# A change to a kernel

A Trainium2 kernel in Tile for eight cores. Each change is traced through the code before it is run; then its result is given, and at the end why.

## The inputs

From the reference program:

~~~python
kernel_name = 'mk_adj_preln_d2_adj_r2_79a6ce'
~~~

The reference program's inputs, by name, type and shape, before any split over the cores:

~~~text
x: bfloat16 [4096, 128]
adj: bfloat16 [4096, 4096]
L0_gnn_W0: bfloat16 [128, 128]
L0_gnn_b0: bfloat16 [128]
L0_gnn_W1: bfloat16 [128, 128]
L0_gnn_b1: bfloat16 [128]
L1_gnn_W: bfloat16 [128, 128]
L1_gnn_b: bfloat16 [128]
~~~

## The kernel

This version passes the check below.

~~~python
import numpy as np
import concourse.bass as bass
from concourse import mybir
from concourse.masks import make_identity
BF = mybir.dt.bfloat16
F32 = mybir.dt.float32
I32 = mybir.dt.int32
ALU = mybir.AluOpType
ACTF = mybir.ActivationFunctionType
AX = mybir.AxisListType.X
XY = mybir.AxisListType.XY
ET = mybir.EngineType
GROUPS = [list(range(8))]
N, E, P, R, T = 4096, 128, 128, 8, 4
OWN = N // R
W1 = 130
HO = 256
NW = 2 * W1
SCALE = 1.0 / float(E) ** 0.5
EPS = 1e-5
SAFE = 50.0
def input_shard_spec():
    row = ("core_a", "core_b", "hbm")
    return {"x": (row, None), "adj": (row, None)}
def kernel(tc, ins, outs):
    nc = tc.nc
    x, adj, out = ins["x"], ins["adj"], outs[0]
    V, S, PE, G, SP = nc.vector, nc.scalar, nc.tensor, nc.gpsimd, nc.sync
    with (
        tc.tile_pool(name="sb", bufs=1) as sb,
        tc.tile_pool(name="wk", bufs=4) as wk,
        tc.tile_pool(name="wx", bufs=3) as wx,
        tc.tile_pool(name="wm", bufs=7) as wm,
        tc.tile_pool(name="pa", bufs=2, space=bass.MemoryType.PSUM) as pa,
        tc.tile_pool(name="pt", bufs=2, space=bass.MemoryType.PSUM) as pt,
        tc.tile_pool(name="pg", bufs=1, space=bass.MemoryType.PSUM) as pg,
    ):
        hT = [[sb.tile([P, HO], BF, name=f"hT{l}{h}") for h in range(2)] for l in range(2)]
        nat = [[sb.tile([P, NW], BF, name=f"nat{l}{h}") for h in range(2)] for l in range(2)]
        hTall = [[sb.tile([P, R, HO], BF, name=f"hTall{l}{h}") for h in range(2)] for l in range(2)]
        natall = [[sb.tile([P, R, NW], BF, name=f"natall{l}{h}") for h in range(2)] for l in range(2)]
        hs = [sb.tile([P, 2 * E], BF, name=f"hs{h}") for h in range(2)]
        hsall = [sb.tile([P, R, 2 * E], BF, name=f"hsall{h}") for h in range(2)]
        res = [sb.tile([P, 2 * E], BF, name=f"res{h}") for h in range(2)]
        resall = [sb.tile([P, R, 2 * E], BF, name=f"resall{h}") for h in range(2)]
        fl = sb.tile([P, 2], F32, name="fl")
        fla = sb.tile([P, R, 2], F32, name="fla")
        fb = sb.tile([P, 2], F32, name="fb")
        fba = sb.tile([P, R, 2], F32, name="fba")
        fm = sb.tile([P, 2], F32, name="fm")
        fma = sb.tile([P, R, 2], F32, name="fma")
        shared = [t[:] for t in (*hTall[0], *hTall[1], *natall[0], *natall[1], *hsall, *resall, fla, fba, fma)]
        with (
            tc.collective(replica_groups=GROUPS, shared_outs=shared, sems=15) as cc,
            tc.manual_schedule(engines={ET.PE, ET.DVE, ET.Activation, ET.Pool, ET.SP}),
        ):
            free = list(cc.sems)
            def gather(dst, src):
                sem = free.pop(0)
                inc = cc.remote_dma_broadcast_einops(dst, src, remote_sem=sem, repeat="R p f -> S p R f")
                cc.wait_inc(sem, inc, acquire=[dst])
            def own_nat(l, t):
                return nat[l][t // 2][:, (t % 2) * W1:(t % 2) * W1 + E]
            x_sb = sb.tile([P, T, E], BF, name="x_sb")
            adjn = [sb.tile([P, T, 512], BF, name=f"adjn{r}") for r in range(R)]
            def load_adj(r):
                return SP.dma_start(out=adjn[r][:], in_=adj[:, r * 512:(r + 1) * 512].rearrange("(p t) j -> p t j", t=T))
            SP.dma_start(out=x_sb[:], in_=x[:, :].rearrange("(p t) e -> p t e", t=T))
            for r in range(3):
                load_adj(r)
            warm = sb.tile([P, 512], BF, name="warm")
            V.memset(warm[:], 0.0)
            ident = sb.tile([P, P], BF, name="ident")
            make_identity(nc, ident[:])
            mhalf = sb.tile([P, T], F32, name="mhalf")
            G.memset(mhalf[:], -0.5)
            for l in range(2):
                for h in range(2):
                    G.memset(nat[l][h][:].rearrange("p (t w) -> p t w", w=W1)[:, :, E:W1], 1.0)
            ones = sb.tile([P, P], BF, name="ones")
            G.memset(ones[:], 1.0)
            ones32 = sb.tile([P, P], F32, name="ones32")
            G.memset(ones32[:], 1.0)
            pw_ = pt.tile([P, 512], F32, name="tp")
            for _ in range(8):
                PE.matmul(pw_[:], lhsT=warm[:, 0:P], rhs=warm[:], start=True, stop=True, skip_group_check=True)
            mv = [wk.tile([P, 2, 2], F32, name="mv") for h in range(2)]
            rs = [wk.tile([P, 2], F32, name="rs") for h in range(2)]
            u0 = [wk.tile([P, E], F32, name="u") for t in range(T)]
            n2 = sb.tile([P, 8], F32, name="n2")
            sts = [wk.tile([P, 6], F32, name="st") for t in range(T)]
            def stats(t):
                V.bn_stats(sts[t][:], x_sb[:, t, :])
            def aggr(t):
                V.bn_aggr(mv[t // 2][:, t % 2, :], sts[t][:])
            def rstd(h):
                V.tensor_scalar(rs[h][:], mv[h][:, :, 1], EPS, None, op0=ALU.add)
                G.tensor_tensor(rs[h][:], rs[h][:], mhalf[:, 0:2], op=ALU.pow)
            def hT_own(h, ev):
                ph = pa.tile([P, 1024], BF, name="att")
                for k in range(2):
                    PE.transpose(ph[:, k * P:(k + 1) * P], own_nat(0, 2 * h + k), ident[:])
                e = ev(hT[0][h][:], ph[:, 0:HO])
                gather(hTall[0][h][:], hT[0][h][:])
                return e
            adjT = [sb.tile([P, 2, T, OWN], BF, name=f"adjT{q}") for q in range(4)]
            mskT = [sb.tile([P, 2, T, OWN], BF, name=f"mskT{q}") for q in range(4)]
            def transpose_half(r, tp, ev, early=False):
                    q, r2 = divmod(r, 2)
                    ps = pa.tile([P, 1024], BF, name="att") if early else pt.tile([P, 1024], BF, name="tp")
                    for t2 in range(2):
                        for t in range(T):
                            src = adjn[r][:, t, :].rearrange("p (c s) -> p s c", s=T)[:, 2 * tp + t2, :]
                            PE.transpose(ps[:, t2 * 512 + t * P:t2 * 512 + (t + 1) * P], src, ident[:])
                    o = adjT[q][:, r2, 2 * tp:2 * tp + 2, :].rearrange("p t i -> p (t i)")
                    return lambda: ev(o, ps[:])
            def masks(r, halves=(0, 1)):
                q, r2 = divmod(r, 2)
                for tp in halves:
                    o = adjT[q][:, r2, 2 * tp:2 * tp + 2, :].rearrange("p t i -> p (t i)")
                    V.tensor_scalar(mskT[q][:, r2, 2 * tp:2 * tp + 2, :].rearrange("p t i -> p (t i)"), o, 0.0, None, op0=ALU.is_gt)
            for t in range(3):
                stats(t)
            aggr(0)
            stats(3)
            aggr(1)
            rstd(0)
            aggr(2)
            aggr(3)
            rstd(1)
            for t in range(2):
                V.tensor_scalar(u0[t][:], x_sb[:, t, :], mv[0][:, t, 0:1], 0.0, op0=ALU.subtract, op1=ALU.max)
            nmr = wk.tile([P, 2], F32, name="nmr")
            for t in range(2):
                V.tensor_scalar(own_nat(0, t), u0[t][:], rs[0][:, t:t + 1], None, op0=ALU.mult)
            V.scalar_tensor_tensor(nmr[:], mv[1][:, :, 0], -1.0, rs[1][:], op0=ALU.mult, op1=ALU.mult)
            for t in range(2):
                S.activation(own_nat(0, 2 + t), x_sb[:, 2 + t, :], ACTF.Relu, bias=nmr[:, t:t + 1], scale=rs[1][:, t:t + 1])
            e0 = transpose_half(0, 0, V.tensor_copy)
            hT_own(0, V.tensor_copy)
            e0()
            e0 = transpose_half(0, 1, S.copy)
            last = hT_own(1, S.copy)
            e0()
            for h in range(2):
                gather(natall[0][h][:], nat[0][h][:])
            wn = sb.tile([P, 3, E], BF, name="wn")
            brow = sb.tile([1, 3, E], BF, name="brow")
            names = (("L0_gnn_W0", "L0_gnn_b0"), ("L0_gnn_W1", "L0_gnn_b1"), ("L1_gnn_W", "L1_gnn_b"))
            for r in range(3, R):
                d = load_adj(r)
                if r == 3:
                    tc.add_manual_dep(d.ins, last.ins.name, mybir.DependencyInfo(mybir.DependencyClass.Sync, mybir.DependencyReason.DATA), reason="exchange first")
                    for k, (w, b) in enumerate(names):
                        SP.dma_start(out=wn[:, k, :], in_=ins[w][:, :])
                        SP.dma_start(out=brow[:, k, :], in_=ins[b][:].unsqueeze(0))
            for h in range(2):
                G.tensor_tensor(n2[:, 4 + 2 * h:6 + 2 * h], rs[h][:], rs[h][:], op=ALU.mult)
                G.tensor_tensor(n2[:, 4 + 2 * h:6 + 2 * h], n2[:, 4 + 2 * h:6 + 2 * h], mv[h][:, :, 1], op=ALU.mult)
            G.tensor_scalar(n2[:, 4:8], n2[:, 4:8], float(E), None, op0=ALU.mult)
            nz = sb.tile([P, T], F32, name="nz")
            V.tensor_scalar(nz[:], adjn[0][:, :, 0], 0.0, None, op0=ALU.not_equal)
            V.tensor_reduce(fl[:, 0:1], nz[:], axis=AX, op=ALU.add)
            e0 = transpose_half(1, 0, V.tensor_copy, True)
            e1 = transpose_half(1, 1, S.copy, True)
            masks(0, (0,))
            e0()
            masks(0, (1,))
            e1()
            masks(1)
            WT = sb.tile([P, 3, E], BF, name="WT")
            bT = sb.tile([P, 3], F32, name="bT")
            ident32 = sb.tile([P, P], F32, name="ident32")
            bB = sb.tile([P, E], F32, name="bB")
            def weights():
                pw = pt.tile([P, 1024], BF, name="tp")
                for k in range(3):
                    PE.transpose(pw[:, k * E:(k + 1) * E], wn[:, k, :], ident[:])
                S.copy(WT[:].rearrange("p k e -> p (k e)"), pw[:, 0:3 * E])
                pb = pt.tile([P, 512], F32, name="tp")
                for k in range(3):
                    PE.matmul(pb[:, k:k + 1], lhsT=brow[0:1, k, :], rhs=ones[0:1, 0:1], start=True, stop=True, skip_group_check=True)
                PE.matmul(pb[:, 128:256], lhsT=ones[0:1, :], rhs=brow[0:1, 2, :], start=True, stop=True, skip_group_check=True)
                V.tensor_copy(bT[:], pb[:, 0:3])
                V.tensor_copy(bB[:], pb[:, 128:256])
                G.tensor_copy(ident32[:], ident[:])
            def own_sums(l, dst, ts):
                pS = pt.tile([P, 512], F32, name="tp")
                for t in ts:
                    PE.matmul(pS[:, 0:1], lhsT=own_nat(l, t), rhs=ones[:, 0:1], start=(t == ts[0]), stop=(t == ts[-1]), skip_group_check=True)
                V.tensor_copy(dst, pS[:, 0:1])
            bc = {}
            def counts():
                own_sums(0, fl[:, 1:2], range(T))
                gather(fla[:], fl[:])
            def bounds_a():
                V.memset(fb[:], 0.0)
                po = pt.tile([P, 512], F32, name="tp")
                for h in range(2):
                    PE.matmul(po[:, h * 256:(h + 1) * 256], lhsT=WT[:, 0, :], rhs=hT[0][h][:], start=True, stop=True, skip_group_check=True)
                bc["sq"] = sq = wk.tile([P, 512], BF, name="sq")
                S.activation(sq[:], po[:], ACTF.Square, bias=bT[:, 0:1])
            def bounds_b():
                pS = pt.tile([P, 512], F32, name="tp")
                for t in range(T):
                    PE.matmul(pS[:, t:t + 1], lhsT=bc["sq"][:, t * P:(t + 1) * P], rhs=ones[:, 0:1], start=True, stop=True, skip_group_check=True)
                V.tensor_copy(n2[:, 0:4], pS[:, 0:4])
                V.tensor_reduce(fb[:, 0:1], n2[:], axis=AX, op=ALU.max)
                gather(fba[:], fb[:])
            rk = nc.inline_tensor(np.repeat(np.arange(8, dtype=np.float32)[:, None] * OWN, P, 1), name="rkoff")
            pidf = sb.tile([P, 1], F32, name="pidf")
            iota_i = sb.tile([P, T], F32, name="iota_i")
            def rowids():
                pid = G.partition_id()
                G.dma_start(out=pidf[:], in_=rk[bass.ds(pid, 1), :].rearrange("o p -> p o"))
                G.iota(iota_i[:], pattern=[[1, T]], base=0, channel_multiplier=T, allow_small_or_imprecise_dtypes=True)
            alpha = sb.tile([P, T], F32, name="alpha")
            oma = sb.tile([P, T], F32, name="oma")
            dOma = sb.tile([P, T, P], BF, name="dOma")
            dAl = sb.tile([P, T, P], BF, name="dAl")
            nf = sb.tile([P, 1], F32, name="nf")
            gi = sb.tile([P, T], F32, name="gi")
            unsafe = sb.tile([1, 1], I32, name="unsafe")
            safe = sb.tile([1, 1], F32, name="safe")
            sc = sb.tile([P, 1], F32, name="sc")
            mg = sb.tile([P, 2], F32, name="mg")
            mm = sb.tile([1, 1], F32, name="mm")
            def mixing_a():
                V.tensor_reduce(mg[:, 1:2], fla[:, :, 0], axis=AX, op=ALU.add)
                means_a(0)
            def mixing_b():
                pn = pt.tile([P, 512], F32, name="tp")
                PE.matmul(pn[:, 0:1], lhsT=ones32[:], rhs=mg[:, 1:2], start=True, stop=True, skip_group_check=True)
                V.tensor_copy(nf[:], pn[:, 0:1])
                V.tensor_scalar(gi[:], iota_i[:], pidf[:], nf[:], op0=ALU.add, op1=ALU.is_ge)
                G.tensor_scalar(alpha[:], gi[:], 0.5, None, op0=ALU.mult)
                G.tensor_scalar(oma[:], gi[:], -0.5, 1.0, op0=ALU.mult, op1=ALU.add)
                for t in range(T):
                    G.tensor_scalar(dOma[:, t, :], ident[:], oma[:, t:t + 1], None, op0=ALU.mult)
                    G.tensor_scalar(dAl[:, t, :], ident[:], alpha[:, t:t + 1], None, op0=ALU.mult)
            def safety_a():
                V.tensor_reduce(mg[:, 0:1], fba[:, :, 0], axis=AX, op=ALU.max)
            def safety_b():
                pn = pt.tile([P, 512], F32, name="tp")
                PE.matmul(pn[0:1, 128:256], lhsT=mg[:, 0:1], rhs=ident32[:], start=True, stop=True, skip_group_check=True)
                V.tensor_reduce(mm[:], pn[0:1, 128:256], axis=AX, op=ALU.max)
                V.tensor_scalar(safe[:], mm[:], SAFE / SCALE, None, op0=ALU.is_le)
                G.tensor_scalar(unsafe[:], safe[:], -1.0, 1.0, op0=ALU.mult, op1=ALU.add)
            def safety_c():
                pn = pt.tile([P, 512], F32, name="tp")
                PE.matmul(pn[:, 0:1], lhsT=ones32[0:1, :], rhs=safe[0:1, 0:1], start=True, stop=True, skip_group_check=True)
                V.tensor_copy(sc[:], pn[:, 0:1])
            def guard(h):
                V.tensor_scalar(hTo[h][:], hT[1][h][:], sc[:], None, op0=ALU.mult)
            s8 = [sb.tile([P, 2], F32, name=f"s8{l}") for l in range(2)]
            Sbc = [sb.tile([P, E], F32, name=f"Sbc{l}") for l in range(2)]
            dS = [sb.tile([P, P], F32, name=f"dS{l}") for l in range(2)]
            def means_a(l):
                V.tensor_reduce(s8[l][:, 0:1], fla[:, :, 1] if l == 0 else fma[:], axis=AX if l == 0 else XY, op=ALU.add)
                V.tensor_scalar(dS[l][:], ident[:], s8[l][:, 0:1], None, op0=ALU.mult)
            def means_b(l):
                pS = pt.tile([P, 512], F32, name="tp")
                PE.matmul(pS[:, 0:P], lhsT=ones32[:], rhs=dS[l][:], start=True, stop=True, skip_group_check=True)
                V.tensor_scalar(Sbc[l][:], pS[:, 0:P], 0.5 / N, None, op0=ALU.mult)
            agg = [None, None]
            hTo = [sb.tile([P, HO], BF, name=f"hTo{h}") for h in range(2)]
            def att_exp(u):
                l, ih, chunks, msk, first, final = u["d"]
                ps = pa.tile([P, 1024], F32, name="att")
                for k, (r, tj) in enumerate(chunks):
                    PE.matmul(ps[:, k * 256:(k + 1) * 256], lhsT=hTall[l][tj // 2][:, r, (tj % 2) * P:(tj % 2 + 1) * P], rhs=hT[0][ih][:] if l == 0 else hTo[ih][:], start=True, stop=True, skip_group_check=True)
                u["ex"] = wx.tile([P, 1024], BF, name="ex")
                S.activation(u["ex"][:], ps[:], ACTF.Exp, scale=SCALE)
            def mul(u):
                l, ih, chunks, msk, first, final = u["d"]
                u["em"] = wm.tile([P, 1024], BF, name="em")
                pat = "p (a b i) -> p a b i" if len(msk.shape) == 4 else "p (a i) -> p a i"
                kw = dict(a=2, b=2) if len(msk.shape) == 4 else dict(a=4)
                V.tensor_tensor(u["em"][:].rearrange(pat, **kw), u["ex"][:].rearrange(pat, **kw), msk, op=ALU.mult)
            def agg_mm(u):
                l, ih, chunks, msk, first, final = u["d"]
                if first:
                    agg[ih] = pg.tile([P, 512], F32, name=f"agg{ih}")
                for k, (r, tj) in enumerate(chunks):
                    rhs = natall[l][tj // 2][:, r, (tj % 2) * W1:(tj % 2) * W1 + E + 1]
                    for t2 in range(2):
                        PE.matmul(agg[ih][:, t2 * 256:t2 * 256 + E + 1], lhsT=u["em"][:, k * 256 + t2 * P:k * 256 + (t2 + 1) * P], rhs=rhs, start=(first and k == 0 and t2 == 0), stop=(final and k == 3), skip_group_check=True)
            def rank_unit(l, ih, r, first, final):
                q, r2 = divmod(r, 2)
                return {"d": (l, ih, [(r, t) for t in range(T)], mskT[q][:, r2, :, ih * 256:(ih + 1) * 256], first, final)}
            def pair_unit(l, ih, q, jh, first, final):
                return {"d": (l, ih, [(2 * q + r2, 2 * jh + k) for r2 in range(2) for k in range(2)], mskT[q][:, :, 2 * jh:2 * jh + 2, ih * 256:(ih + 1) * 256], first, final)}
            def stream(units, lag, now, mid, post):
                masked = done = 0
                for n, u in enumerate(units):
                    att_exp(u)
                    for f in mid[n]:
                        f()
                    while masked < n + (n in now):
                        mul(units[masked])
                        masked += 1
                    while done < masked and done <= n - lag(done):
                        agg_mm(units[done])
                        done += 1
                    for f in post[n]:
                        f()
                for k in range(masked, len(units)):
                    mul(units[k])
                for k in range(done, len(units)):
                    agg_mm(units[k])
            zz = sb.tile([P, T], F32, name="zz")
            za = sb.tile([P, T], F32, name="za")
            Gx = sb.tile([P, T, E], F32, name="Gx")
            x1 = sb.tile([P, T, E], F32, name="x1")
            x1b = sb.tile([P, T, E], F32, name="x1b")
            def sums_of(h):
                return agg[h][:].rearrange("p (t w) -> p t w", w=256)[:, :, E]
            def ratio(c, h, first):
                hsl = slice(2 * h, 2 * h + 2)
                den = wk.tile([P, 2], F32, name="den")
                c["ra"] = wk.tile([P, 2], F32, name="ra")
                V.tensor_scalar(den[:], sums_of(h), 0.5, None, op0=ALU.max)
                if first:
                    V.tensor_scalar(zz[:, hsl], sums_of(h), 0.0, None, op0=ALU.is_equal)
                V.reciprocal(c["ra"][:], den[:])
                if not first:
                    V.tensor_tensor(c["ra"][:], alpha[:, hsl], c["ra"][:], op=ALU.mult)
            def chain0(h):
                c = {}
                def s1():
                    pv = c["pv"] = pt.tile([P, 512], F32, name="tp")
                    for k in range(2):
                        t = 2 * h + k
                        PE.matmul(pv[:, k * P:(k + 1) * P], lhsT=own_nat(0, t), rhs=dOma[:, t, :], start=(k == 0), stop=False, skip_group_check=True)
                    ratio(c, h, True)
                    for k in range(2):
                        t = 2 * h + k
                        U = wk.tile([P, E], BF, name="U")
                        dra = wk.tile([P, P], BF, name="dra")
                        V.scalar_tensor_tensor(U[:], Sbc[0][:], zz[:, t:t + 1], agg[h][:, k * 256:k * 256 + E], op0=ALU.mult, op1=ALU.add)
                        V.tensor_scalar(dra[:], dAl[:, t, :], c["ra"][:, k:k + 1], None, op0=ALU.mult)
                        c[k] = (U, dra)
                def s2():
                    pv = c["pv"]
                    for k in range(2):
                        PE.matmul(pv[:, k * P:(k + 1) * P], lhsT=c[k][0][:], rhs=c[k][1][:], start=False, stop=True, skip_group_check=True)
                    c["vT"] = wk.tile([P, 256], BF, name="vT")
                    V.tensor_copy(c["vT"][:], pv[:, 0:256])
                def s3():
                    po = pt.tile([P, 512], F32, name="tp")
                    PE.matmul(po[:, 0:256], lhsT=WT[:, 0, :], rhs=c["vT"][:], start=True, stop=True, skip_group_check=True)
                    V.tensor_scalar(hT[1][h][:], po[:, 0:256], bT[:, 0:1], 0.0, op0=ALU.add, op1=ALU.max)
                    gather(hTall[1][h][:], hT[1][h][:])
                def s4():
                    po = pt.tile([P, 512], F32, name="tp")
                    for k in range(2):
                        o = po[:, k * E:(k + 1) * E]
                        PE.matmul(o, lhsT=ones[0:1, :], rhs=brow[0:1, 1, :], start=True, stop=False, skip_group_check=True)
                        PE.matmul(o, lhsT=hT[1][h][:, k * P:(k + 1) * P], rhs=WT[:, 1, :], start=False, stop=True, skip_group_check=True)
                    V.tensor_copy(nat[1][h][:].rearrange("p (t w) -> p t w", w=W1)[:, :, 0:E], po[:, 0:256].rearrange("p (t w) -> p t w", w=E))
                    gather(natall[1][h][:], nat[1][h][:])
                def s5():
                    own_sums(1, fm[:, h:h + 1], (2 * h, 2 * h + 1))
                return s1, s2, s3, s4, s5
            def own_terms(h):
                for t in (2 * h, 2 * h + 1):
                    G.tensor_scalar(Gx[:, t, :], own_nat(1, t), oma[:, t:t + 1], None, op0=ALU.mult)
            def lone_terms():
                G.tensor_tensor(za[:], zz[:], gi[:], op=ALU.mult)
                for t in range(T):
                    zs = wk.tile([P, E], F32, name="zs")
                    G.tensor_scalar(zs[:], Sbc[1][:], za[:, t:t + 1], None, op0=ALU.mult)
                    G.tensor_tensor(Gx[:, t, :], Gx[:, t, :], zs[:], op=ALU.add)
            deg2 = sb.tile([P, T, 2], F32, name="deg2")
            deg = sb.tile([P, T], F32, name="deg")
            dis = sb.tile([P, T], F32, name="dis")
            def degree_add(a, b, t):
                G.tensor_tensor(adjn[a][:, t, :], adjn[a][:, t, :], adjn[b][:, t, :], op=ALU.add)
            def degree(k, t):
                junk = wk.tile([P, 512], BF, name="junk")
                V.tensor_scalar(junk[:], adjn[4 * k][:, t, :], 1.0, 0.0, op0=ALU.mult, op1=ALU.add, accum_out=deg2[:, t, k:k + 1])
            def degree_end():
                V.tensor_reduce(deg[:], deg2[:], axis=AX, op=ALU.add)
                V.tensor_scalar(deg[:], deg[:], 1.0, None, op0=ALU.add)
                G.tensor_tensor(dis[:], deg[:], mhalf[:], op=ALU.pow)
            def chain1(h):
                c = {}
                hsl = slice(2 * h, 2 * h + 2)
                def s1():
                    ratio(c, h, False)
                    for k in range(2):
                        V.scalar_tensor_tensor(x1[:, 2 * h + k, :], agg[h][:, k * 256:k * 256 + E], c["ra"][:, k:k + 1], Gx[:, 2 * h + k, :], op0=ALU.mult, op1=ALU.add)
                    for k in range(2):
                        t = 2 * h + k
                        V.scalar_tensor_tensor(x1[:, t, :], x1[:, t, :], 0.0, x_sb[:, t, :], op0=ALU.max, op1=ALU.add)
                def s2():
                    m = c["m"] = wk.tile([P, 2, 2], F32, name="mv")
                    st = [wk.tile([P, 6], F32, name="st") for k in range(2)]
                    for k in range(2):
                        V.bn_stats(st[k][:], x1[:, 2 * h + k, :])
                    for k in range(2):
                        V.bn_aggr(m[:, k, :], st[k][:])
                    r_ = c["r"] = wk.tile([P, 2], F32, name="rs")
                    V.scalar_tensor_tensor(r_[:], m[:, :, 1], EPS, deg[:, hsl], op0=ALU.add, op1=ALU.mult)
                    G.tensor_tensor(r_[:], r_[:], mhalf[:, 0:2], op=ALU.pow)
                    c["u"] = []
                    for k in range(2):
                        u = wk.tile([P, E], F32, name="u")
                        V.tensor_scalar(u[:], x1[:, 2 * h + k, :], m[:, k, 0:1], 0.0, op0=ALU.subtract, op1=ALU.max)
                        c["u"].append(u)
                def s3():
                    for k in range(2):
                        V.tensor_scalar(hs[h][:, k * E:(k + 1) * E], c["u"][k][:], c["r"][:, k:k + 1], None, op0=ALU.mult)
                    gather(hsall[h][:], hs[h][:])
                    G.tensor_tensor(x1b[:, hsl, :], x1[:, hsl, :], bB[:].unsqueeze(1).to_broadcast([P, 2, E]), op=ALU.add)
                return s1, s2, s3
            units = [pair_unit(0, 0, 0, 0, True, False), pair_unit(0, 1, 0, 0, True, False), pair_unit(0, 0, 0, 1, False, False), pair_unit(0, 1, 0, 1, False, False)]
            units += [rank_unit(0, 0, 2, False, False), rank_unit(0, 1, 2, False, False)]
            units += [rank_unit(0, 0, r, False, r == 7) for r in range(3, R)]
            units += [rank_unit(0, 1, r, False, r == 7) for r in range(3, R)]
            units += [pair_unit(1, 0, q, 0, q == 0, False) for q in range(4)]
            units += [pair_unit(1, 1, q, 0, q == 0, False) for q in range(2)]
            units += [pair_unit(1, 0, q, 1, False, q == 3) for q in range(4)]
            units += [pair_unit(1, 1, q, 0, False, False) for q in range(2, 4)]
            units += [pair_unit(1, 1, q, 1, False, q == 3) for q in range(4)]
            A, B, C, D = chain0(0), chain0(1), chain1(0), chain1(1)
            mid = {n: [] for n in range(len(units))}
            post = {n: [] for n in range(len(units))}
            def add_degree(n, a, b, *ts):
                post[n] += [lambda t=t: degree_add(a, b, t) for t in ts]
            tr = {1: 2, 5: 3, 6: 4, 7: 5, 8: 6, 9: 7}
            for n, r in tr.items():
                mid[n] += [lambda r=r: transpose_half(r, 0, S.copy)()]
                post[n] += [lambda r=r: transpose_half(r, 1, V.tensor_copy)(), lambda r=r: masks(r)]
            for n in range(4):
                add_degree(n, 0, 1, n)
            post[2] += [counts]
            post[2] += [rowids]
            post[3] += [mixing_a]
            post[4] += [mixing_b, lambda: means_b(0)]
            mid[10] += [weights]
            post[10] += [bounds_a]
            mid[11] += [bounds_b]
            add_degree(6, 2, 3, 0, 1)
            add_degree(7, 2, 3, 2, 3)
            add_degree(8, 4, 5, 0, 1)
            add_degree(9, 4, 5, 2, 3)
            add_degree(10, 6, 7, 0, 1)
            add_degree(11, 6, 7, 2, 3)
            post[12] += [A[0]]
            mid[13] += [A[1], safety_a]
            mid[14] += [A[2]]
            post[14] += [A[3]]
            mid[15] += [safety_b]
            post[15] += [A[4], safety_c, lambda: guard(0)]
            add_degree(15, 0, 2, 0, 1)
            add_degree(16, 0, 2, 2, 3)
            post[17] += [B[0]]
            mid[18] += [B[1]]
            mid[19] += [B[2]]
            post[19] += [B[3], lambda: guard(1)]
            post[20] += [B[4], lambda: gather(fma[:], fm[:])]
            add_degree(20, 4, 6, 0, 1)
            add_degree(21, 4, 6, 2, 3)
            post[21] += [lambda: own_terms(0), lambda: own_terms(1)]
            for t in range(T):
                post[20 + t] += [lambda t=t: degree(0, t)]
                post[22 + t] += [lambda t=t: degree(1, t)]
            mid[23] += [lambda: means_a(1)]
            mid[24] += [lambda: means_b(1)]
            post[24] += [lone_terms]
            post[25] += [degree_end]
            post[27] += [C[0]]
            post[28] += [C[1]]
            post[29] += [C[2]]
            stream(units, lambda m: 2 if m in (5, 6, 7, 8, 9, 10, 14, 15, 24, 25) else 3, set(tr), mid, post)
            for f in D:
                f()
            go = [pg.tile([P, 512], F32, name=f"agg{h}") for h in range(2)]
            ov = out[:, :].rearrange("(r p t) e -> p r t e", p=P, t=T)
            def gcn(ih, jh):
                first = jh == 0
                if ih == jh:
                    for k in range(2):
                        PE.matmul(go[ih][:, k * P:(k + 1) * P], lhsT=hs[ih][:, k * E:(k + 1) * E], rhs=ident[:], start=(first and k == 0), stop=False, skip_group_check=True)
                for r in range(R):
                    for k in range(2):
                        q, r2 = divmod(r, 2)
                        PE.matmul(go[ih][:, 0:256], lhsT=hsall[jh][:, r, k * E:(k + 1) * E], rhs=adjT[q][:, r2, 2 * jh + k, ih * 256:(ih + 1) * 256], start=(first and ih != jh and r == 0 and k == 0), stop=(jh == 1 and r == 7 and k == 1), skip_group_check=True)
            gcn(0, 0)
            gcn(1, 0)
            keep = pt.tile([P, 512], F32, name="tp")
            for _ in range(18):
                PE.matmul(keep[:, 0:256], lhsT=ident[:], rhs=hs[0][:], start=True, stop=True, skip_group_check=True)
            gT = [wk.tile([P, 256], BF, name="vT") for _ in range(2)]
            def finish(ih):
                fo = pt.tile([P, 512], F32, name="tp")
                for k in range(2):
                    PE.matmul(fo[:, k * E:(k + 1) * E], lhsT=gT[ih][:, k * P:(k + 1) * P], rhs=WT[:, 2, :], start=True, stop=True, skip_group_check=True)
                for k in range(2):
                    t = 2 * ih + k
                    V.scalar_tensor_tensor(res[ih][:, k * E:(k + 1) * E], fo[:, k * E:(k + 1) * E], dis[:, t:t + 1], x1b[:, t, :], op0=ALU.mult, op1=ALU.add)
                gather(resall[ih][:], res[ih][:])
                SP.dma_start(out=ov[:, :, 2 * ih:2 * ih + 2, :], in_=resall[ih][:].rearrange("p r (t e) -> p r t e", t=2))
            gcn(0, 1)
            S.copy(gT[0][:], go[0][:, 0:256])
            gcn(1, 1)
            finish(0)
            S.copy(gT[1][:], go[1][:, 0:256])
            finish(1)
~~~

## The check

Each version is built for the chip and then run in the instruction-level simulator with its race detector on. The run must end, and the outputs must be finite and agree with the reference within bounds. A version can fail by a data race, a semaphore race, a deadlock, NaN or inf, wrong values, a read of memory that it has not written, or a refusal by the build. The simulator fills memory that was never written with NaN and refuses most reads of bytes that still belong to an earlier tile. Tile gives a tile its slot at its first write; tiles of one tag take their slots in the order in which the code first writes them, while other ready work may be reordered; a deadlock over slots is found when the kernel is built.

## Change 1, to the kernel above

~~~diff
--- before.py
+++ after.py
@@ -43,15 +43,13 @@
         hsall = [sb.tile([P, R, 2 * E], BF, name=f"hsall{h}") for h in range(2)]
         res = [sb.tile([P, 2 * E], BF, name=f"res{h}") for h in range(2)]
         resall = [sb.tile([P, R, 2 * E], BF, name=f"resall{h}") for h in range(2)]
-        fl = sb.tile([P, 2], F32, name="fl")
-        fla = sb.tile([P, R, 2], F32, name="fla")
-        fb = sb.tile([P, 2], F32, name="fb")
-        fba = sb.tile([P, R, 2], F32, name="fba")
+        fl = sb.tile([P, 4], F32, name="fl")
+        fla = sb.tile([P, R, 4], F32, name="fla")
         fm = sb.tile([P, 2], F32, name="fm")
         fma = sb.tile([P, R, 2], F32, name="fma")
-        shared = [t[:] for t in (*hTall[0], *hTall[1], *natall[0], *natall[1], *hsall, *resall, fla, fba, fma)]
+        shared = [t[:] for t in (*hTall[0], *hTall[1], *natall[0], *natall[1], *hsall, *resall, fla, fma)]
         with (
-            tc.collective(replica_groups=GROUPS, shared_outs=shared, sems=15) as cc,
+            tc.collective(replica_groups=GROUPS, shared_outs=shared, sems=14) as cc,
             tc.manual_schedule(engines={ET.PE, ET.DVE, ET.Activation, ET.Pool, ET.SP}),
         ):
             free = list(cc.sems)
@@ -147,13 +145,13 @@
             wn = sb.tile([P, 3, E], BF, name="wn")
             brow = sb.tile([1, 3, E], BF, name="brow")
             names = (("L0_gnn_W0", "L0_gnn_b0"), ("L0_gnn_W1", "L0_gnn_b1"), ("L1_gnn_W", "L1_gnn_b"))
+            order = [(wn[:, k, :], ins[w][:, :]) for k, (w, b) in enumerate(names)] + [(brow[:, k, :], ins[b][:].unsqueeze(0)) for k, (w, b) in enumerate(names)]
+            for k, (o, i) in enumerate(order):
+                d = SP.dma_start(out=o, in_=i)
+                if k == 0:
+                    tc.add_manual_dep(d.ins, last.ins.name, mybir.DependencyInfo(mybir.DependencyClass.Sync, mybir.DependencyReason.DATA), reason="exchange first")
             for r in range(3, R):
-                d = load_adj(r)
-                if r == 3:
-                    tc.add_manual_dep(d.ins, last.ins.name, mybir.DependencyInfo(mybir.DependencyClass.Sync, mybir.DependencyReason.DATA), reason="exchange first")
-                    for k, (w, b) in enumerate(names):
-                        SP.dma_start(out=wn[:, k, :], in_=ins[w][:, :])
-                        SP.dma_start(out=brow[:, k, :], in_=ins[b][:].unsqueeze(0))
+                load_adj(r)
             for h in range(2):
                 G.tensor_tensor(n2[:, 4 + 2 * h:6 + 2 * h], rs[h][:], rs[h][:], op=ALU.mult)
                 G.tensor_tensor(n2[:, 4 + 2 * h:6 + 2 * h], n2[:, 4 + 2 * h:6 + 2 * h], mv[h][:, :, 1], op=ALU.mult)
@@ -190,23 +188,23 @@
                     PE.matmul(pS[:, 0:1], lhsT=own_nat(l, t), rhs=ones[:, 0:1], start=(t == ts[0]), stop=(t == ts[-1]), skip_group_check=True)
                 V.tensor_copy(dst, pS[:, 0:1])
             bc = {}
-            def counts():
-                own_sums(0, fl[:, 1:2], range(T))
-                gather(fla[:], fl[:])
             def bounds_a():
-                V.memset(fb[:], 0.0)
                 po = pt.tile([P, 512], F32, name="tp")
                 for h in range(2):
                     PE.matmul(po[:, h * 256:(h + 1) * 256], lhsT=WT[:, 0, :], rhs=hT[0][h][:], start=True, stop=True, skip_group_check=True)
                 bc["sq"] = sq = wk.tile([P, 512], BF, name="sq")
                 S.activation(sq[:], po[:], ACTF.Square, bias=bT[:, 0:1])
             def bounds_b():
+                V.memset(fl[:, 3:4], 0.0)
                 pS = pt.tile([P, 512], F32, name="tp")
                 for t in range(T):
-                    PE.matmul(pS[:, t:t + 1], lhsT=bc["sq"][:, t * P:(t + 1) * P], rhs=ones[:, 0:1], start=True, stop=True, skip_group_check=True)
-                V.tensor_copy(n2[:, 0:4], pS[:, 0:4])
-                V.tensor_reduce(fb[:, 0:1], n2[:], axis=AX, op=ALU.max)
-                gather(fba[:], fb[:])
+                    PE.matmul(pS[:, 0:1], lhsT=own_nat(0, t), rhs=ones[:, 0:1], start=(t == 0), stop=(t == T - 1), skip_group_check=True)
+                for t in range(T):
+                    PE.matmul(pS[:, 4 + t:5 + t], lhsT=bc["sq"][:, t * P:(t + 1) * P], rhs=ones[:, 0:1], start=True, stop=True, skip_group_check=True)
+                V.tensor_copy(fl[:, 1:2], pS[:, 0:1])
+                V.tensor_copy(n2[:, 0:4], pS[:, 4:8])
+                V.tensor_reduce(fl[:, 2:3], n2[:], axis=AX, op=ALU.max)
+                gather(fla[:], fl[:])
             rk = nc.inline_tensor(np.repeat(np.arange(8, dtype=np.float32)[:, None] * OWN, P, 1), name="rkoff")
             pidf = sb.tile([P, 1], F32, name="pidf")
             iota_i = sb.tile([P, T], F32, name="iota_i")
@@ -227,25 +225,22 @@
             mm = sb.tile([1, 1], F32, name="mm")
             def mixing_a():
                 V.tensor_reduce(mg[:, 1:2], fla[:, :, 0], axis=AX, op=ALU.add)
+                V.tensor_reduce(mg[:, 0:1], fla[:, :, 2], axis=AX, op=ALU.max)
                 means_a(0)
             def mixing_b():
                 pn = pt.tile([P, 512], F32, name="tp")
                 PE.matmul(pn[:, 0:1], lhsT=ones32[:], rhs=mg[:, 1:2], start=True, stop=True, skip_group_check=True)
+                PE.matmul(pn[0:1, 128:256], lhsT=mg[:, 0:1], rhs=ident32[:], start=True, stop=True, skip_group_check=True)
                 V.tensor_copy(nf[:], pn[:, 0:1])
+                V.tensor_reduce(mm[:], pn[0:1, 128:256], axis=AX, op=ALU.max)
                 V.tensor_scalar(gi[:], iota_i[:], pidf[:], nf[:], op0=ALU.add, op1=ALU.is_ge)
-                G.tensor_scalar(alpha[:], gi[:], 0.5, None, op0=ALU.mult)
-                G.tensor_scalar(oma[:], gi[:], -0.5, 1.0, op0=ALU.mult, op1=ALU.add)
+                V.tensor_scalar(safe[:], mm[:], SAFE / SCALE, None, op0=ALU.is_le)
+                V.tensor_scalar(alpha[:], gi[:], 0.5, None, op0=ALU.mult)
+                V.tensor_scalar(oma[:], gi[:], -0.5, 1.0, op0=ALU.mult, op1=ALU.add)
+                G.tensor_scalar(unsafe[:], safe[:], -1.0, 1.0, op0=ALU.mult, op1=ALU.add)
                 for t in range(T):
+                    V.tensor_scalar(dAl[:, t, :], ident[:], alpha[:, t:t + 1], None, op0=ALU.mult)
                     G.tensor_scalar(dOma[:, t, :], ident[:], oma[:, t:t + 1], None, op0=ALU.mult)
-                    G.tensor_scalar(dAl[:, t, :], ident[:], alpha[:, t:t + 1], None, op0=ALU.mult)
-            def safety_a():
-                V.tensor_reduce(mg[:, 0:1], fba[:, :, 0], axis=AX, op=ALU.max)
-            def safety_b():
-                pn = pt.tile([P, 512], F32, name="tp")
-                PE.matmul(pn[0:1, 128:256], lhsT=mg[:, 0:1], rhs=ident32[:], start=True, stop=True, skip_group_check=True)
-                V.tensor_reduce(mm[:], pn[0:1, 128:256], axis=AX, op=ALU.max)
-                V.tensor_scalar(safe[:], mm[:], SAFE / SCALE, None, op0=ALU.is_le)
-                G.tensor_scalar(unsafe[:], safe[:], -1.0, 1.0, op0=ALU.mult, op1=ALU.add)
             def safety_c():
                 pn = pt.tile([P, 512], F32, name="tp")
                 PE.matmul(pn[:, 0:1], lhsT=ones32[0:1, :], rhs=safe[0:1, 0:1], start=True, stop=True, skip_group_check=True)
@@ -382,7 +377,6 @@
             def degree_end():
                 V.tensor_reduce(deg[:], deg2[:], axis=AX, op=ALU.add)
                 V.tensor_scalar(deg[:], deg[:], 1.0, None, op0=ALU.add)
-                G.tensor_tensor(dis[:], deg[:], mhalf[:], op=ALU.pow)
             def chain1(h):
                 c = {}
                 hsl = slice(2 * h, 2 * h + 2)
@@ -434,56 +428,55 @@
                 post[n] += [lambda r=r: transpose_half(r, 1, V.tensor_copy)(), lambda r=r: masks(r)]
             for n in range(4):
                 add_degree(n, 0, 1, n)
-            post[2] += [counts]
             post[2] += [rowids]
-            post[3] += [mixing_a]
-            post[4] += [mixing_b, lambda: means_b(0)]
-            mid[10] += [weights]
-            post[10] += [bounds_a]
-            mid[11] += [bounds_b]
+            post[4] += [weights, bounds_a]
+            mid[5].insert(0, bounds_b)
             add_degree(6, 2, 3, 0, 1)
             add_degree(7, 2, 3, 2, 3)
             add_degree(8, 4, 5, 0, 1)
             add_degree(9, 4, 5, 2, 3)
-            add_degree(10, 6, 7, 0, 1)
-            add_degree(11, 6, 7, 2, 3)
+            post[9] += [mixing_a]
+            post[10] += [mixing_b]
+            add_degree(10, 6, 7, 0)
+            mid[11] += [safety_c, lambda: means_b(0)]
+            add_degree(11, 6, 7, 1, 2)
+            add_degree(12, 6, 7, 3)
             post[12] += [A[0]]
-            mid[13] += [A[1], safety_a]
-            mid[14] += [A[2]]
-            post[14] += [A[3]]
-            mid[15] += [safety_b]
-            post[15] += [A[4], safety_c, lambda: guard(0)]
-            add_degree(15, 0, 2, 0, 1)
-            add_degree(16, 0, 2, 2, 3)
+            mid[14] += [A[1]]
+            mid[15] += [A[2], lambda: guard(0)]
+            post[15] += [A[3], A[4], lambda: own_terms(0)]
             post[17] += [B[0]]
-            mid[18] += [B[1]]
-            mid[19] += [B[2]]
-            post[19] += [B[3], lambda: guard(1)]
-            post[20] += [B[4], lambda: gather(fma[:], fm[:])]
-            add_degree(20, 4, 6, 0, 1)
-            add_degree(21, 4, 6, 2, 3)
-            post[21] += [lambda: own_terms(0), lambda: own_terms(1)]
+            add_degree(17, 0, 2, 0, 1)
+            post[18] += [B[1]]
+            post[19] += [B[2], lambda: guard(1)]
+            post[20] += [B[3]]
+            mid[21] += [B[4], lambda: gather(fma[:], fm[:])]
+            add_degree(21, 0, 2, 2, 3)
+            post[21] += [lambda: own_terms(1)]
+            add_degree(22, 4, 6, 0, 1)
+            add_degree(23, 4, 6, 2, 3)
             for t in range(T):
-                post[20 + t] += [lambda t=t: degree(0, t)]
-                post[22 + t] += [lambda t=t: degree(1, t)]
-            mid[23] += [lambda: means_a(1)]
-            mid[24] += [lambda: means_b(1)]
-            post[24] += [lone_terms]
-            post[25] += [degree_end]
+                post[21 + t] += [lambda t=t: degree(0, t)]
+                post[23 + t] += [lambda t=t: degree(1, t)]
+            mid[24] += [lambda: means_a(1)]
+            mid[25] += [lambda: means_b(1)]
+            post[25] += [lone_terms]
+            post[26] += [degree_end]
             post[27] += [C[0]]
             post[28] += [C[1]]
             post[29] += [C[2]]
             stream(units, lambda m: 2 if m in (5, 6, 7, 8, 9, 10, 14, 15, 24, 25) else 3, set(tr), mid, post)
             for f in D:
                 f()
+            G.tensor_tensor(dis[:], deg[:], mhalf[:], op=ALU.pow)
             go = [pg.tile([P, 512], F32, name=f"agg{h}") for h in range(2)]
             ov = out[:, :].rearrange("(r p t) e -> p r t e", p=P, t=T)
-            def gcn(ih, jh):
+            def gcn(ih, jh, ranks=range(R)):
                 first = jh == 0
-                if ih == jh:
+                if ih == jh and 0 in ranks:
                     for k in range(2):
                         PE.matmul(go[ih][:, k * P:(k + 1) * P], lhsT=hs[ih][:, k * E:(k + 1) * E], rhs=ident[:], start=(first and k == 0), stop=False, skip_group_check=True)
-                for r in range(R):
+                for r in ranks:
                     for k in range(2):
                         q, r2 = divmod(r, 2)
                         PE.matmul(go[ih][:, 0:256], lhsT=hsall[jh][:, r, k * E:(k + 1) * E], rhs=adjT[q][:, r2, 2 * jh + k, ih * 256:(ih + 1) * 256], start=(first and ih != jh and r == 0 and k == 0), stop=(jh == 1 and r == 7 and k == 1), skip_group_check=True)
@@ -504,7 +497,8 @@
                 SP.dma_start(out=ov[:, :, 2 * ih:2 * ih + 2, :], in_=resall[ih][:].rearrange("p r (t e) -> p r t e", t=2))
             gcn(0, 1)
             S.copy(gT[0][:], go[0][:, 0:256])
-            gcn(1, 1)
+            gcn(1, 1, range(3))
             finish(0)
+            gcn(1, 1, range(3, R))
             S.copy(gT[1][:], go[1][:, 0:256])
             finish(1)
~~~

### Trace

1. The diff, in order.
 - Buffers: `fl` goes to `[P, 4]` and `fla` to `[P, R, 4]`; `fb` and `fba` go; `sems=15` becomes 14.
 - SP: three `wn` and three `brow` loads move ahead of `load_adj(3..7)`; the manual edge to `last` sits on the first of them.
 - `counts` is merged into `bounds_b`, which writes `pS` columns 0 and 4 to 7 (tag "tp") and `fl` columns 1, 2, 3.
 - `safety_a` and `safety_b` go into `mixing_a` and `mixing_b`; `alpha`, `oma`, `dAl` move from Pool to DVE.
 - The `dis` power moves after the D chain.
 - The schedule: `weights`, bounds, mixing, A, B, degree and means entries are renumbered.
 - `gcn` takes `ranks`; `gcn(1, 1)` is split around `finish(0)`.

2. Semaphores. Remaining `gather` calls: `hTall[0]` 2, `natall[0]` 2, `fla` 1, `hTall[1]` 2, `natall[1]` 2, `fma` 1, `hsall` 2, `resall` 2, which is 14. `free.pop(0)` therefore succeeds 14 times with a separate semaphore each. The increments of two `gather` calls cannot meet in one wait. `fba` has no reader left: `safety_a`, its only one, is gone, and `shared` drops it too.

3. Are all four columns of `fl` written before the broadcast? Column 0 comes from `V.tensor_reduce(fl[:, 0:1], nz[:]...)` before the stream. In `bounds_b`, `V.memset(fl[:, 3:4], 0.0)`, `V.tensor_copy(fl[:, 1:2], pS[:, 0:1])` and `V.tensor_reduce(fl[:, 2:3], n2[:]...)` precede `gather(fla[:], fl[:])`. Nothing writes `fl` afterwards. Receivers read `fla[:, :, 0]`, `fla[:, :, 2]` and `fla[:, :, 1]`, matching count, bound and sum. Closed.

4. Does `bounds_b` corrupt PSUM? The four matmuls into `pS[:, 0:1]` run with start at t=0 and stop at t=3, then four single matmuls start in columns 4 to 7. The Trainium skill's PSUM page says `first_mm` clears written-bits over the whole bank but not data. The sum in column 0 is complete by then, so nothing accumulates after the clear. In `mixing_b`, `pn[:, 0:1]` and `pn[0:1, 128:256]` are each single matmuls; the second leaves column 0's data intact. Both are coded before the DVE reads, and Tile serialises two engines on one bank.

5. Inputs of the early `weights` at `post[4]`. `wn` and `brow` are loaded by SP instructions coded well before the stream. The edge hangs on k == 0, and the target `last` is an Activation copy coded earlier, which needs x and `adjn[0]` at most. It does not need any later SP load, so no cycle. `bounds_a` reads `WT`, `hT[0]` and `bT`, all written above. `n2[:, 4:8]` is written by Pool before the stream. `mid[5].insert(0, bounds_b)` puts it ahead of rank 3's transpose, after `sq`. `ident32`, read at `post[10]`, is written in `weights`.

6. "tp" slots, two. `weights` takes `pw` (emptied by Activation) and `pb` (emptied by DVE), then `po` (Activation), then `pS` (DVE), then the transpose tiles. Each is emptied before the second next is written. The only long-lived tile is `pv`: `post[12]` to `mid[14]` for A. At n = 13 there is no transpose (`tr` covers 1 and 5 to 9) and no mid or post entry that takes "tp". For B, `post[17]` to `post[18]`, likewise none. `mid[11]` takes `safety_c` and `means_b`, both emptied at once. No slot cycle.

7. Is `agg[0]` finished at A[0]? Head-0 units are 0, 2, 4, 6 to 10. At n = 12, `masked` reaches 12, and `lag(10)` is 2, so `agg_mm(10)` is coded at n = 12 before `post[12]`. For B, unit 15 with lag 2 falls at n = 17, before `post[17]`. The layer-1 tiles start at `agg_mm(16)`, n = 19, and `agg_mm(20)`, n = 23, after A[0] and B[0] have read the old ones. C at `post[27]`: unit 25, lag 2, n = 27. Closed.

8. Chain inputs. `mixing_a` at `post[9]` yields `mg` and `dS[0]`; `mixing_b` at `post[10]` yields `gi`, `oma`, `dAl`, `dOma`; `means_b(0)` at `mid[11]` yields `Sbc[0]`. A[0] at `post[12]` reads `dOma` and `dAl`. `pidf` and `iota_i` come from `post[2]`. `safe` is written at `post[10]` and read by `safety_c` at `mid[11]`, which gives `sc` before `guard(0)`.

9. Could layer 1 read `hTo` or `hTall[1]` too early? `mid[15]` runs A[2] (writes `hT[1][0]`, broadcasts) and then `guard(0)`; `att_exp(16)` comes at n = 16. Units 20 and 21 use `hTo[1]` with `hTall[1][0]`: B[2] and `guard(1)` are at `post[19]`, before n = 20. Units 22 to 25 use `hTall[1][1]`, broadcast at `post[19]`. `natall[1][0]` is broadcast at `post[15]` and read by `agg_mm(16)` at n = 19; `natall[1][1]` at `post[20]`, first read by `agg_mm(22)` at n = 25. All sources precede their readers.

10. Means and own terms. `fm` column 0 is written by A[4] at `post[15]`, column 1 by B[4] at `mid[21]`, followed by the broadcast; `means_a(1)` is at `mid[24]`, `means_b(1)` at `mid[25]`, `lone_terms` at `post[25]`. `own_terms(0)` follows A[3] inside `post[15]`; `own_terms(1)` at `post[21]` follows B[3] at `post[20]`. All of `Gx` is ready before `post[27]`.

11. Degrees. 6+7 for t=0 at `post[10]`, t=1,2 at 11, t=3 at 12; rank 6 was transposed at n = 8 and rank 7 at n = 9, before these writes. 0+2 for t=0,1 at `post[17]` and t=2,3 at `post[21]`; `degree(0, t)` runs at 21 + t, with the add listed first in `post[21]`. 4+6 for t=0,1 at `post[22]`, t=2,3 at `post[23]`; `degree(1, t)` runs at 23 + t. At `post[26]`, `degree(1, 3)` is appended before `degree_end`. `chain1` reads `deg` at `post[28]`. `dis` is now computed after D and first read in `finish(0)`.

12. Operands moved to DVE. `alpha`, `oma` and `dAl` are SBUF, with fp32 scalars `alpha[:, t:t + 1]`; the Trainium skill's VectorE page allows a `[P, 1]` scalar per partition. Pool still reads only SBUF: `unsafe` from `safe`, `dOma` from `ident` and `oma`. No PSUM operand reached Pool.

13. Split `gcn(1, 1)`. `range(3)` contains 0, so the `hs[1]` identity terms run once; `range(3, R)` skips them. Trips: r = 0, 1, 2, then 3 to 7, with stop at r = 7, k = 1. No start occurs in either part, so the partial sum in `go[1]` survives. `finish(0)` writes `fo` in pool `pt`, a different bank, and needs only `gT[0]`, `dis` and `x1b`. "vT" has A, B and two `gT`: four tiles in four slots. `gT[1]` is copied after the last part.

14. Weighing. No fault was met. The riskiest new access is the combined `fla` read at `post[9]`, closed by all four `fl` columns being written before `gather(fla[:], fl[:])`; next is `guard(0)` at `mid[15]`, closed by `safety_c` at `mid[11]` and A[2] listed before it. Remaining doubt lies in the unprinted internals of the collective. The forecast is a pass.

Verdict before the run: it passes the check (chance of passing: 90 in 100).

### Result

The version passed the check.

## Why change 1 passed

A near version read memory that it had not written, or went out of bounds:

~~~text
concourse.bass_interp.WorkerFailure: Worker process crashed during simulation: 2 (exit code 1), 4 (exit code 1), 5 (exit code 1), 6 (exit code 1), 7 (exit code 1)
Worker 2 raised RuntimeError: Attempt to read data for sbuf tensor hTo1_333 (id: 95) accessed memory that's uninitialized
(The other workers' errors are in this exception's `raised`, and on stderr.)
~~~

From that version to this one:

~~~diff
--- before.py
+++ after.py
@@ -448,6 +448,6 @@
             post[17] += [B[0]]
             add_degree(17, 0, 2, 0, 1)
-            mid[19] += [B[1]]
-            mid[20] += [B[2], lambda: guard(1)]
+            post[18] += [B[1]]
+            post[19] += [B[2], lambda: guard(1)]
             post[20] += [B[3]]
             mid[21] += [B[4], lambda: gather(fma[:], fm[:])]
~~~

`stream` calls `att_exp(u)` first for every n, then `mid[n]`, then `post[n]`. The place to look at is `hTo[1]`, which `guard(1)` writes and `att_exp` reads as its moving operand when `ih` is 1 in layer 1. Counting `units`, indices 16 to 19 are `pair_unit(1, 0, ...)` and index 20 is the first `pair_unit(1, 1, ...)`, so the first read of `hTo[1]` is `att_exp` at n = 20.

The near version had `mid[20] += [B[2], lambda: guard(1)]`, which runs after that `att_exp`. No earlier line writes `hTo[1]`, and the message names `hTo1_333` as uninitialized.

In the version that passed, `post[19] += [B[2], lambda: guard(1)]` writes it after unit 19 and before unit 20. `B[1]`, now at `post[18]`, still makes `vT` before `B[2]` (its old place, `mid[19]`, also precedes `post[19]`), and `B[2]`, listed first, writes `hT[1][1]` before `guard(1)` reads it. `safety_c` at `mid[11]` supplies `sc`.

The deciding rule comes from the code (the order inside `stream`) together with the message: a tile that a matmul reads in program order before any write is refused by the simulator as uninitialized. The other head has slightly more margin: `guard(0)` at `mid[15]`, ahead of `post[15]`, precedes `att_exp` at n = 16.

The trace in hindsight. The forecast was right. Step 9 decided it: it places `B[2]` and `guard(1)` "at `post[19]`, before n = 20" and the first use of `hTo[1]` at unit 20, exactly the margin that the near version lost. Step 14 names the `fla` read and `guard(0)` as the riskiest, but step 9 had already closed `guard(1)`.

Step 13 is false in one phrase: `finish(0)` "needs only `gT[0]`, `dis` and `x1b`". It also reads `WT[:, 2, :]`, which `weights` writes at `post[4]`. The finding stands.

The doubt in step 14 about "unprinted internals of the collective" is settled for the simulator by the pass; a chip was not run.

To carry over. When a schedule entry that writes a tile moves between `mid[n]` and `post[n]`, find the first unit that reads the tile and the order of read, mid and post inside one trip: here a write in `mid[20]` comes after unit 20's read, and one in `post[19]` before it.
